# A change to a kernel

A Trainium2 kernel in raw Bass. Each change is traced through the code before it is run; then its result is given, and at the end why.

## The inputs

From the reference program:

~~~python
kernel_name = 'mk_gnn_preln_d2_gnn_r64_f3a61f'
~~~

The reference program's inputs, by name, type and shape:

~~~text
x: float32 [100000, 64]
src: int32 [50000]
dst: int32 [50000]
edge_attr_64: float32 [50000, 64]
edge_type_32: int32 [50000]
L0_gnn_W1: float32 [64, 128]
L0_gnn_b1: float32 [128]
L0_gnn_W2: float32 [128, 64]
L0_gnn_b2: float32 [64]
L1_gnn_relation_weight: float32 [32, 64, 64]
L1_gnn_res_w1: float32 [64, 64]
L1_gnn_res_w2: float32 [64, 64]
~~~

## The kernel

This version passes the check below. Parts that the changes do not touch are left out, as marked.

~~~python
import itertools
from contextlib import ExitStack
import concourse.bass as bass
from concourse import mybir
ALU = mybir.AluOpType
ACT = mybir.ActivationFunctionType
AX = mybir.AxisListType
F32 = mybir.dt.float32
F16 = mybir.dt.float16
I32 = mybir.dt.int32
P = 128
N = 100000
E = 50000
D = 64
HID = 128
R = 32
EPS = 1e-5
MM = 512
CB = 16
BROWS = P * CB
NB = -(-N // BROWS)
NPAD = NB * BROWS
BW = CB * D
TAIL_P = (N - (NB - 1) * BROWS) // CB
TAIL_SPLIT = TAIL_P // 16 * 16
TW = D + 2
KN = NB * CB
KE = 392
EFULL = E // KE
ETAIL = E - EFULL * KE
GT = 14
GE = KE // GT
EPAD = P * KE
ESPLIT = 112
GW = GT * D
SC = GT + 1
DW = D + 1
RG = 4
RW = 3 * D
PART_STEPS = (0, 8, 15, 20, 24, 28)
PARTS = len(PART_STEPS) - 1
PART_COLS = [(KE - GT * PART_STEPS[k + 1], KE - GT * PART_STEPS[k]) for k in range(PARTS)]
PART_TILES = [-(-(hi - lo + R - 1) // RG) * RG for lo, hi in PART_COLS]
PART_TILE0 = [sum(PART_TILES[:k]) for k in range(PARTS + 1)]
KS = PART_TILE0[PARTS]
KH = max(PART_TILES)
NJ = KS // RG
KEY_PAD = 1 << 20
SKIP = 1 << 20
SLOT_SKIP = 1 << 24
FAR = 1e30
TINY = 1e-30
OWN = 5
OWN_EARLY = 12
NBR = 10
QX = 5
Q_STEPS = NB + 3
Q_EARLY = 20
SUM2 = 4
SB = 3
ZW = 1668
ZN = KS * RW // ZW
def after(eng, sem, value):
    if value > 0:
        eng.wait_ge(sem, value)
class Steps:
    def __init__(self, eng, sem):
        self.eng, self.sem, self.n = eng, sem, 0
    def did(self, ins):
        ins.then_inc(self.sem, 1)
        self.n += 1
    def wait(self):
        self.eng.wait_ge(self.sem, self.n)
    def do(self, ins):
        self.did(ins)
        self.wait()
def build(nc, x, src, dst, eattr, etype, w1, b1, w2, b2, relw, rw1, rw2, out):
    with ExitStack() as ctx:
        def sb(name, shape, dt=F32):
            return ctx.enter_context(nc.sbuf_tensor(name, shape, dt))
        def sem(name):
            return ctx.enter_context(nc.semaphore(name))
        def ring(name, n=2):
            return [sem(f"{name}_{k}") for k in range(n)]
        def sems(prefix, names):
            return {k: sem(f"{prefix}_{k}") for k in names.split()}
        node_rows = nc.dram_tensor("input_and_place_by_node", (NPAD, TW), F32).ap()
        g1_t = nc.dram_tensor("g1_by_node_and_edge", (NPAD + EPAD, D), F32).ap()
        h_t = nc.dram_tensor("h_by_node_and_edge", (NPAD + EPAD, D), F32).ap()
# ... lines 90 to 96 stand in the diff
        spare = sb("spare", [P, 7 * P])
        diag, w1_sb, res_in, fix_two, fix_t, fix_hid = [spare[:, k * P:(k + 1) * P] for k in range(6)]
        first_row = sb("first_row", [P, P])
        carry = sb("carry", [P, P])
        w2_sb = sb("w2_sb", [P, D])
        b1_sb = sb("b1_sb", [P, 1])
        b2_sb = sb("b2_sb", [P, D])
        res_sb = sb("res_sb", [P, P])
        res1_sb = sb("res1_sb", [P, P])
        key = sb("key", [P, KE + 1])
        dsti = sb("dsti", [P, KE + 1], I32)
        dsafe = sb("dsafe", [P, KE], I32)
        src_i = sb("src_i", [P, KE], I32)
        same = sb("same", [P, KE + 1])
        goes_on = sb("goes_on", [P, KE])
        ends = sb("ends", [P, KE])
        dinv_e = sb("dinv_e", [P, KE])
        m_idx = sb("m_idx", [P, KE], I32)
        outi = sb("outi", [P, KE], I32)
        relf = sb("relf", [P, KE])
        pos = sb("pos", [P, KE])
        tmp_a = sb("tmp_a", [P, KE + 1])
        tmp_b = sb("tmp_b", [P, KE + 1])
        hm = sb("hm", [P, KE])
        onesk = sb("onesk", [P, KE])
        cnt = sb("cnt", [P, 6, R])
        cnti = sb("cnti", [P, 2, R], I32)
        lane_i = sb("lane_i", [P, 1], I32)
        lane_no = sb("lane_no", [P, 1])
        rel_no = sb("rel_no", [P, R])
        tile_reli = sb("tile_reli", [1, KS], I32)
        t_stat = sb("t_stat", [P, 2, 5, CB])
        q_stat = sb("q_stat", [P, 2, 5, CB])
        estat = sb("estat", [P, 2, 6, GT])
        fix_s = sb("fix_s", [P, 12])
        fix_i = sb("fix_i", [P, 1], I32)
        head_a = sb("head_a", [P, 1], I32)
        head_m = sb("head_m", [P, 1], I32)
        last_i = sb("last_i", [P, 1], I32)
        last_row = sb("last_row", [P, TW])
        smax = sb("smax", [P, 2])
        last_run = sb("last_run", [P, DW])
        hsum = sb("hsum", [P, DW])
        hs1 = sb("hs1", [P, DW])
        fix_row = sb("fix_row", [P, D])
        fix_x1 = sb("fix_x1", [P, D])
        fix_c = sb("fix_c", [P, D])
        fix_h = sb("fix_h", [P, D])
        fix_g1 = sb("fix_g1", [P, D])
        fix_out = sb("fix_out", [P, D])
        h_last = sb("h_last", [P, D])
        pause = sb("pause", [P, 2])
        arena = sb("arena", [P, KE * D])
        work = sb("work", [P, 17664])
        banks = ctx.enter_context(nc.psum_tensor("banks", [P, 8, MM], F32))
        def part(buffer, at, shape, dt=F32):
            n = 1
            for k in shape:
                n *= k
            words = buffer[:, at:at + (n + 1) // 2] if dt == F16 else buffer[:, at:at + n]
            words = words if dt == F32 else words.bitcast(dt)
            if len(shape) == 1:
                return words
            if len(shape) == 2:
                return words.rearrange("p (a b) -> p a b", b=shape[1])
            return words.rearrange("p (a b c) -> p a b c", b=shape[1], c=shape[2])
        tx = part(arena, 0, [3, BW])
        tsq = part(arena, 3 * BW, [BW])
        trows = part(arena, 4 * BW, [2, CB, TW])
        near = [part(arena, k * GT * TW, [GT, TW]) for k in range(6)]
        sum2 = part(arena, 0, [SUM2, GT, D])
        Q0 = 4 * BW + 2 * CB * TW
        iota_h = part(arena, Q0, [KN], F16)
        lo_hot = [part(arena, Q0 + KN // 2 + k * GT * P // 2, [GT, P], F16) for k in range(2)]
        hi_hot = part(arena, Q0 + KN // 2 + GT * P, [4, KN], F16)
# ... lines 172 to 180 left out
        before = part(arena, H0 + 6 * KN + NB, [NB])
# ... lines 182 to 223 left out
        tile_no = part(pos, 2 * P, [KH], F16)
        tile_rel = part(tmp_b, 2 * P, [KH], F16)
        perm = part(work, 0, [2, GT, RW])
        rel_sb = part(work, 5376, [R, P])
        slot_w = part(work, 9472, [SB, RG, RW])
# ... lines 229 to 250 left out
        slot_row = dsafe
# ... lines 252 to 278 left out
        Q = sems("q", "turned at h relu u g1 added x1 hn hturned ht o os out")
# ... lines 280 to 283 left out
        S = sems("e", "centered square var std self mat d1 run place a turned at h relu u g1")
# ... lines 285 to 292 left out
        C = sems("perm", "mat hs run hf")
        c_ef, c_hd, c_sent = ring("perm_features"), sem("perm_hd_loaded"), ring("perm_sent")
        rel = sems("rel", "turned ht tr z th q score")
        rel_in = ring("rel_loaded", SB)
        pick = sems("pick", "turned lanes spread hot found done")
        edge_steps = sem("edge_steps")
        f = sems("f", "mat weighed run share nb two masked summed turned t o os half out")
# ... lines 300 to 314 left out
        def all_landed(eng, signals, counts):
            for q, signal in enumerate(signals):
                eng.wait_ge(signal, counts[q] if isinstance(counts, list) else counts)
# ... lines 318 to 321 left out
        def step_part(s):
            return max(k for k in range(PARTS) if PART_STEPS[k] <= s)
# ... lines 324 to 329 left out
        def spread_work():
# ... lines 331 to 334 left out
            for s in range(GE + 1):
                room = 31.0
                while left and s > PART_STEPS[left[0][0] + 1] or left and s == GE:
# ... lines 338 to 348 left out
        def _(dve):
            v = nc.vector
            tt, ts, stt = v.tensor_tensor, v.tensor_scalar, v.scalar_tensor_tensor
            def link(ins, signal, n):
                ins.then_inc(signal, 1)
                dve.wait_ge(signal, n)
# ... lines 355 to 366 left out
            o.do(ts(dsafe[:], key[:, 0:KE], float(N - 1), None, ALU.min))
# ... lines 368 to 373 left out
            o.do(stt(out=hi_key[:], in0=hm[:].bitcast(I32), scalar=float(CB), in1=tmp_b[:, 0:KE].bitcast(I32), op0=ALU.mult, op1=ALU.add))
# ... lines 375 to 387 left out
            o.did(ts(last_i[:], key[:, KE - 1:KE], float(N - 1), None, ALU.min))
            o.wait()
            o.do(tt(tmp_b[:, 0:KE], goes_on[:], tmp_b[:, 0:KE], ALU.max))
            o.did(stt(out=outi[:], in0=tmp_b[:, 0:KE], scalar=float(SKIP), in1=key[:, 0:KE], op0=ALU.mult, op1=ALU.add))
            o.did(stt(out=fix_i[:], in0=fix_s[:, 0:1], scalar=float(SKIP), in1=key[:, 0:1], op0=ALU.mult, op1=ALU.add))
            o.did(stt(out=head_m[:], in0=fix_s[:, 3:4], scalar=-1.0, in1=head_a[:], op0=ALU.add, op1=ALU.add))
# ... lines 394 to 396 left out
            o.did(ts(head_a[:], head_m[:], -float(NPAD), None, ALU.add))
# ... lines 398 to 401 left out
            o.do(stt(out=carry[:], in0=first_row[:], scalar=key[:, KE - 1:KE], in1=upper[:], op0=ALU.is_equal, op1=ALU.mult))
# ... lines 403 to 442 left out
            o.do(stt(out=incl, in0=incl, scalar=float(NPAD - 1), in1=node_f, op0=ALU.add, op1=ALU.subtract))
# ... lines 444 to 451 left out
            o.did(v.tensor_copy(tile_no, iota_i[:, 0:KH]))
# ... lines 453 to 470 left out
            def t_rows(b):
# ... lines 472 to 477 left out
                stt(out=trows[:, b % 2, :, 0:D], in0=cols(tx[:, b % 3]), scalar=0.0, in1=wide(st[:, 4, :], CB),
# ... lines 479 to 505 left out
            def q_h_rows(b):
# ... lines 507 to 511 left out
                stt(out=cols(qh[:, b % 2]), in0=cols(qxc), scalar=0.0, in1=wide(st[:, 4, :], CB),
                    op0=ALU.max, op1=ALU.mult).then_inc(Q["hn"], 1)
            def leaky(to, of):
                return stt(out=to, in0=of, scalar=0.01, in1=of, op0=ALU.mult, op1=ALU.max)
            def q_result(b):
                dve.wait_ge(Q["os"], 2 * (b + 1))
# ... lines 518 to 551 left out
            def e_self(g):
# ... lines 553 to 556 left out
                stt(out=cols(eself), in0=cols(exd[:, g % 2]), scalar=0.0, in1=wide(st[:, 5, :], GT),
# ... lines 558 to 576 left out
                dve.wait_ge(S["d1"], 2 * (g + 1))
                v.tensor_tensor_scan(out=erun[:, q], data0=emat[:, q], data1=ed1[:, q], initial=0.0,
                                     op0=ALU.mult, op1=ALU.add).then_inc(S["run"], 1)
                e_self(g)
                if g < GE - 1:
                    e_centre(g + 1)
                dve.wait_ge(S["run"], g + 1)
                dve.wait_ge(S["self"], g + 1)
                after(dve, S["turned"], 2 * (g - 1))
                after(dve, e_a[q], 16 * (g // 2))
                a = cols(ea[:, q])
                oe.do(tt(a, by_column(erun[:, q])[:, 1:SC, :], cols(eself), ALU.add))
                tt(a, a, wide(dinv_e[:, group(g)], GT), ALU.mult).then_inc(S["a"], 1)
                if g > 0:
                    e_g1(g - 1)
                for r in range(g * R // GE, (g + 1) * R // GE):
                    count_edges(0, r)
            e_centre(0)
            for g in range(GE):
                step_e(g)
                for k in beside_e(g):
                    step_q(k)
            fo = Steps(dve, fix["ve"])
            fo.did(v.tensor_copy(last_run[:, 0:D], by_feature(erun[:, (GE - 1) % 2])[:, :, GT]))
            at_step["last run 0"] = fo.n
            dve.wait_ge(placed, 16)
            fo.did(v.tensor_copy(last_i[:], last_row[:, D:D + 1]))
            e_g1(GE - 1)
            dve.wait_ge(fix_in, 16)
            dve.wait_ge(fix["pe"], 1)
            fo.did(stt(out=fix_two[:, 0:D], in0=bank(0)[:, 0:D], scalar=fix_s[:, 7:8], in1=fix_row[:], op0=ALU.mult, op1=ALU.add))
            at_step["fix a"] = fo.n
            dve.wait_ge(fix["pe"], 4)
            fo.did(ts(fix_g1[:], bank(3)[:, 0:D], fix_s[:, 7:8], None, ALU.mult))
            at_step["fix g1"] = fo.n
            all_landed(dve, e_g1s, EDGE_ROWS)
            all_landed(dve, e_a, EDGE_ROWS)
            os = Steps(dve, sort)
            od = oe
            od.did(v.memset(erun[:, 1], 0.0))
            od.wait()
            def sort_starts(k):
                lo, hi = PART_COLS[k]
                dve.wait_ge(counted, (k + 1) * R)
                dve.wait_ge(prep_pe, 5 + k)
                os.did(ts(pos[:, 0:hi - lo], relf[:, lo:hi], float(R), float(SLOT_SKIP), ALU.is_equal, ALU.mult))
                totals, before = bank(7)[:, 384:384 + R], bank(7)[:, 384 + R:384 + 2 * R]
                os.do(v.tensor_copy(cnti[:, 0, :], totals))
                os.do(ts(cnti[:, 1, :], cnti[:, 0, :], P - 1, None, ALU.add))
                os.do(ts(cnti[:, 0, :], cnti[:, 1, :], 7, None, ALU.logical_shift_right))
                os.do(v.tensor_copy(cnt[:, 1, :], cnti[:, 0, :]))
                os.do(v.tensor_tensor_scan(out=cnt[:, 2, :], data0=onesk[:, 0:R], data1=cnt[:, 1, :],
                                           initial=0.0, op0=ALU.mult, op1=ALU.add))
                os.do(tt(cnt[:, 3, :], cnt[:, 2, :], cnt[:, 1, :], ALU.subtract))
                os.do(stt(out=cnt[:, 5, :], in0=cnt[:, 3, :], scalar=float(P), in1=before, op0=ALU.mult, op1=ALU.add))
                os.do(ts(cnt[:, 4, :], cnt[:, 5, :], -1.0, None, ALU.add))
                os.do(v.memset(tile_rel[0:1, :], 0.0))
            def tile_relation(k, r):
                n = PART_TILES[k]
                os.do(stt(out=tile_rel[0:1, 0:n], in0=tile_no[0:1, 0:n], scalar=cnt[0:1, 2, r:r + 1],
                          in1=tile_rel[0:1, 0:n], op0=ALU.is_ge, op1=ALU.add))
            def place(k, r):
                lo, hi = PART_COLS[k]
                at, one, run = pos[:, 0:hi - lo], tmp_b[:, 0:hi - lo], tmp_b[:, P:P + hi - lo]
                os.do(ts(one, relf[:, lo:hi], rel_no[:, r:r + 1], None, ALU.is_equal))
                os.do(v.tensor_tensor_scan(out=run, data0=onesk[:, 0:hi - lo], data1=one, initial=cnt[:, 4, r:r + 1],
                                           op0=ALU.mult, op1=ALU.add))
                os.do(tt(run, run, one, ALU.mult))
                os.do(tt(at, at, run, ALU.add))
                if r < R - 1:
                    tile_relation(k, r)
            def slots_found(k):
                lo, hi = PART_COLS[k]
                at, t0, n = pos[:, 0:hi - lo], PART_TILE0[k], PART_TILES[k]
                pos_i, lanes_i = tmp_b[:, 0:hi - lo].bitcast(I32), tmp_b[:, P:P + hi - lo].bitcast(I32)
                os.do(v.tensor_copy(pos_i, at))
# ... lines 653 to 659 stand in the diff
                os.did(v.tensor_copy(tile_reli[0:1, t0:t0 + n], tile_rel[0:1, 0:n]))
                os.wait()
                at_step[f"tiles {k}"] = os.n
            def d_centre(g):
                st = estat[:, g % 2]
                x1 = dx1[:, g % 2]
                dve.wait_ge(G["x1"], g + 1)
                od.do(v.tensor_reduce(st[:, 0, :], cols(x1), AX.X, ALU.add))
                od.do(ts(st[:, 1, :], st[:, 0, :], 1.0 / D, None, ALU.mult))
                tt(cols(dxc), cols(x1), wide(st[:, 1, :], GT), ALU.subtract).then_inc(S["centered"], 1)
            def d_variance(g):
                st = estat[:, g % 2]
                dve.wait_ge(S["square"], GE + g + 1)
                od.do(v.tensor_reduce(st[:, 0, :], cols(dsq), AX.X, ALU.add))
                ts(st[:, 2, :], st[:, 0, :], 1.0 / D, EPS, ALU.mult, ALU.add).then_inc(S["var"], 1)
            def d_h_rows(g):
                st = estat[:, g % 2]
                dve.wait_ge(S["std"], GE + g + 1)
                od.do(v.reciprocal(st[:, 4, :], st[:, 3, :]))
                after(dve, d_h[g % 2], 16 * (g // 2))
                stt(out=cols(dh[:, g % 2]), in0=cols(dxc), scalar=0.0, in1=wide(st[:, 4, :], GT),
                    op0=ALU.max, op1=ALU.mult).then_inc(G["h"], 1)
            def step_d(g):
                q = g % 2
                after(dve, G["run"], g)
                od.do(v.tensor_copy(by_feature(ed1[:, q])[:, :, 0], by_feature(erun[:, 1 - q])[:, :, GT]))
                dve.wait_ge(G["mat"], g + 1)
                dve.wait_ge(G["d1"], g + 1)
                v.tensor_tensor_scan(out=erun[:, q], data0=emat[:, q], data1=ed1[:, q], initial=0.0,
                                     op0=ALU.mult, op1=ALU.add).then_inc(G["run"], 1)
                if g > 0:
                    d_variance(g - 1)
                dve.wait_ge(G["run"], g + 1)
                dve.wait_ge(e_in[q], EDGE_ROWS + 32 * (g // 2 + 1))
                after(dve, d_x1[q], 16 * (g // 2))
                x1 = dx1[:, q]
                od.do(tt(cols(x1), by_column(erun[:, q])[:, 1:SC, :], cols(din[:, q]), ALU.add))
                od.do(tt(cols(x1), cols(x1), wide(dinv_e[:, group(g)], GT), ALU.mult))
                od.do(tt(x1, x1, dxd[:, q], ALU.add))
                tt(cols(x1), cols(x1), b2_over(GT), ALU.add).then_inc(G["x1"], 1)
                if g > 0:
                    d_h_rows(g - 1)
                d_centre(g)
                if g == 0:
                    sort_starts(0)
                for r in range(g * R // GE, (g + 1) * R // GE):
                    place(0, r)
            for g in range(GE):
                step_d(g)
                for k in beside_d(g):
                    step_q(k)
            fo.did(v.tensor_copy(last_run[:, 0:D], by_feature(erun[:, (GE - 1) % 2])[:, :, GT]))
            at_step["last run 1"] = fo.n
            d_variance(GE - 1)
            d_h_rows(GE - 1)
            dve.wait_ge(fix_in, 32)
            dve.wait_ge(fix["pe"], 5)
            fo.do(stt(out=fix_x1[:], in0=bank(0)[:, 0:D], scalar=fix_s[:, 7:8], in1=fix_row[:], op0=ALU.mult, op1=ALU.add))
            fo.do(v.tensor_reduce(fix_s[:, 9:10], fix_x1[:], AX.X, ALU.add))
            fo.do(ts(fix_s[:, 9:10], fix_s[:, 9:10], 1.0 / D, None, ALU.mult))
            fo.do(ts(fix_c[:], fix_x1[:], fix_s[:, 9:10], None, ALU.subtract))
            fo.do(tt(fix_q, fix_c[:], fix_c[:], ALU.mult))
            fo.do(v.tensor_reduce(fix_s[:, 9:10], fix_q, AX.X, ALU.add))
            fo.do(ts(fix_s[:, 10:11], fix_s[:, 9:10], 1.0 / D, EPS, ALU.mult, ALU.add))
            at_step["fix variance"] = fo.n
            dve.wait_ge(fix["act"], 3)
            fo.do(v.reciprocal(fix_s[:, 9:10], fix_s[:, 11:12]))
            fo.did(ts(fix_h[:], fix_c[:], 0.0, fix_s[:, 9:10], ALU.max, ALU.mult))
            at_step["fix h"] = fo.n
            slots_found(0)
            all_landed(dve, d_h, EDGE_ROWS)
            nodes_done(dve)
            oc = oe
            oc.do(v.memset(rel_sb, 0.0))
            at_step["zero"] = oc.n
            oc.did(v.memset(by_feature(pmat)[:, :, GT:SC], 0.0))
# ... lines 736 to 777 left out
            def scores_picked(k, i):
                dve.wait_ge(pick["found"], i + 1)
                n = PART_TILES[k]
                for c in range(2):
                    t = 2 * i_column(k, i) + c
                    after(dve, pick["done"], 2 * i + c)
                    stt(out=picked[:, 0:n], in0=tile_no[:, 0:n], scalar=tile_of[:, t:t + 1], in1=bank(5 + i % 2 * 2)[:, c * KH:c * KH + n],
# ... lines 785 to 794 left out
            def sort_next(s, lo, hi, of):
# ... lines 796 to 798 left out
                first, steps = PART_STEPS[k - 1], PART_STEPS[k] - PART_STEPS[k - 1] - 2
                n = s - first - 1
                if n == -1:
                    for r in range(lo * R // of, hi * R // of):
                        count_edges(k, r)
                if 0 <= n < steps:
                    r0, r1 = n * R // steps, (n + 1) * R // steps
                    for r in range(r0 + lo * (r1 - r0) // of, r0 + hi * (r1 - r0) // of):
                        place(k, r)
                if n == steps - 1 and hi == of:
                    slots_found(k)
            def follow(s):
                n = sum(hi - lo for _, _, lo, hi in work_at[s])
                done = 0
                if s < GE and step_part(s) + 1 < PARTS and s - 1 in PART_STEPS:
# ... lines 814 to 848 left out
            for n, k in enumerate((0, KE - 1)):
                o.did(ts(seen[:, 0:P], last_keys, key[:, k:k + 1], -1.0, ALU.is_equal, ALU.add))
                o.do(ts(seen[:, P:2 * P], first_row[:], key[:, k:k + 1], -1.0, ALU.is_equal, ALU.add))
                o.do(stt(out=seen, in0=seen, scalar=FAR, in1=bank(6)[:, P:3 * P], op0=ALU.mult, op1=ALU.add))
# ... lines 853 to 859 left out
            of = oe
            of.did(v.memset(fmat.rearrange("p (f t) -> p f t", t=SC)[:, :, 0:1], 0.0))
            of.did(v.memset(frun[:, 1], 0.0))
            of.wait()
            at_step["f mat"] = of.n
            def f_post(g):
                q = g % 2
                dve.wait_ge(f["os"], 4 * (g + 1))
                of.do(leaky(flk.rearrange("p k f -> p (k f)"), flk.rearrange("p k f -> p (k f)")))
# ... lines 869 to 871 left out
            def step_f(g):
                q = g % 2
                if g < GE:
# ... lines 875 to 877 left out
                    of.did(v.tensor_copy(fd1.rearrange("p (f t) -> p f t", t=SC)[:, :, 0],
                                         frun[:, 1 - q].rearrange("p (f t) -> p f t", t=SC)[:, :, GT]))
                    of.did(v.tensor_copy(fd1[:, D * SC + 1:FW], weights))
                    of.wait()
# ... lines 882 to 888 left out
                    of.do(ts(st[:, 0, :], run[:, D * SC + 1:FW], TINY, None, ALU.max))
# ... lines 890 to 918 left out
            at_step["fix out"] = fo.n
        def node_block(table, b, lo=0, hi=P):
            at = b * BROWS
            return table[at + lo * CB:at + hi * CB, :].rearrange("(p c) f -> p (c f)", c=CB)
        def edge_group(table, g):
            return table.rearrange("(p t) f -> p (t f)", p=P)[:, g * GW:(g + 1) * GW]
        def features_here(s):
            n = 0
            for k in range(s % 2, s + 1, 2):
                n += 48 if (GE - 1 - k) * GT < ETAIL else 32
            return n
        g1d_t, hd_t = g1_t[NPAD:NPAD + EPAD, :], h_t[NPAD:NPAD + EPAD, :]
        @block.sync
        def _(sp):
            def load(to, of, signal):
                sp.dma_start(to, of).then_inc(signal, 16)
            def load_edges(tile, vec, signal):
                full = vec[0:EFULL * KE].rearrange("(p t) -> p t", t=KE)
                load(tile[0:ESPLIT, 0:KE], full[0:ESPLIT, :], signal)
                load(tile[ESPLIT:EFULL, 0:KE], full[ESPLIT:EFULL, :], signal)
                load(tile[EFULL:P, 0:ETAIL], vec[EFULL * KE:E].unsqueeze(0), signal)
            sp.wait_ge(filled, 1)
            load_edges(dsti, dst, dst_here)
            later = dst[KE:EFULL * KE].rearrange("(p t) -> p t", t=KE)
            load(dsti[0:ESPLIT, KE:KE + 1], later[0:ESPLIT, 0:1], dst_here)
            load(dsti[ESPLIT:EFULL - 1, KE:KE + 1], later[ESPLIT:EFULL - 1, 0:1], dst_here)
            load(dsti[EFULL - 1:EFULL, KE:KE + 1], dst[EFULL * KE:EFULL * KE + 1].unsqueeze(0), dst_here)
            def load_x(b):
                after(sp, T["h"], 2 * (b - 2))
                for lo, hi in ((0, TAIL_SPLIT), (TAIL_SPLIT, TAIL_P)) if b == NB - 1 else ((0, P),):
                    load(tx[lo:hi, b % 3, :], node_block(x, b, lo, hi), t_in[b % 3])
            load_x(0)
            load_x(1)
            sp.wait_ge(filled, 6)
            load_edges(src_i, src, loaded)
            load_edges(eti, etype, loaded)
            load(w1_sb[0:D, :], w1, loaded)
            load(w1_sb[D:P, :], w1, loaded)
            load(w2_sb[:], w2, loaded)
            load(b1_sb[:], b1.unsqueeze(1), loaded)
            load(b2_sb[:], b2.partition_broadcast(P), loaded)
            load(res_in[0:D, 0:D], rw1, loaded)
            load(res_in[D:P, D:P], rw2, loaded)
            load(fix_two[0:D, 0:D], rw1, loaded)
            load(fix_two[D:P, D:P], rw1, loaded)
            def own_after(turn):
                return [g for g in range(OWN_EARLY, GE) if 7 + 5 * (g - OWN_EARLY) // 2 == turn]
            def step_t(b):
                if 1 <= b <= NB:
                    sp.wait_ge(T["h"], 2 * b)
                    load(node_block(node_rows, b - 1), trows[:, (b - 1) % 2].rearrange("p c w -> p (c w)"), t_out[(b - 1) % 2])
                if b + 2 < NB:
                    load_x(b + 2)
                for g in own_after(b):
                    keep_own(g)
                if b >= 4:
                    sp.wait_ge(Q["g1"], 2 * (b - 3))
                    load(node_block(g1_t, b - 4), qg1[:, (b - 4) % 2], q_g1[(b - 4) % 2])
            def load_q(b):
                after(sp, Q["added"], b - 1)
                after(sp, Q["out"], b - QX + 1)
                load(qg1_in[:, b % 2], node_block(g1_t, b), q_in[b % 3])
                for lo, hi in ((0, TAIL_SPLIT), (TAIL_SPLIT, TAIL_P)) if b == NB - 1 else ((0, P),):
                    load(qx[lo:hi, b % QX, :], node_block(x, b, lo, hi), q_in[b % 3])
            def keep_own(g):
                sp.wait_ge(own_got[g % OWN], 16 * GT * (g // OWN + 1))
                load(edge_group(xd_t, g), own[:, g % OWN], own_kept[g % OWN])
            def step_q(k):
                if k + 2 < NB:
                    load_q(k + 2)
                if 1 <= k <= NB:
                    sp.wait_ge(Q["hn"], k)
                    load(node_block(h_t, k - 1), qh[:, (k - 1) % 2], q_h[(k - 1) % 2])
                if k >= 3:
                    b = k - 3
# ... lines 994 to 1000 stand in the diff
                    load(lanes[:, k * ZW:(k + 1) * ZW], zero, zeroed)
                keep_own(g)
            for b in range(NB + 4):
                step_t(b)
            all_landed(sp, q_g1, ROWS_STORED)
            all_landed(sp, own_kept, OWN_KEPT)
            sp.wait_ge(zeroed, 16 * ZN)
            def load_xd(g):
                after(sp, S["self"], g - 1)
                load(exd[:, g % 2], edge_group(xd_t, g), e_in[g % 2])
            def keep_g1(g):
                sp.wait_ge(S["g1"], 2 * (g + 1))
                load(edge_group(g1d_t, g), eg1[:, g % 2], e_g1s[g % 2])
            load_xd(0)
            load_xd(1)
            load_q(0)
            load_q(1)
            for g in range(GE):
                if g + 2 < GE:
                    load_xd(g + 2)
                sp.wait_ge(S["a"], g + 1)
                load(edge_group(a_t, g), ea[:, g % 2], e_a[g % 2])
                if g > 0:
                    keep_g1(g - 1)
                for k in beside_e(g):
                    step_q(k)
            keep_g1(GE - 1)
            def load_d(g):
                after(sp, G["x1"], g - 1)
                load(din[:, g % 2], edge_group(g1d_t, g), e_in[g % 2])
                load(dxd[:, g % 2], edge_group(xd_t, g), e_in[g % 2])
            def keep_h(g):
                sp.wait_ge(G["h"], g + 1)
                load(edge_group(hd_t, g), dh[:, g % 2], d_h[g % 2])
            all_landed(sp, e_g1s, EDGE_ROWS)
            all_landed(sp, e_a, EDGE_ROWS)
            sp.wait_ge(fix["sent"], 16)
            load_d(0)
            load_d(1)
            for g in range(GE):
                if g + 2 < GE:
                    load_d(g + 2)
                sp.wait_ge(G["x1"], g + 1)
                load(edge_group(x1d_t, g), dx1[:, g % 2], d_x1[g % 2])
                if g > 0:
                    keep_h(g - 1)
                for k in beside_d(g):
                    step_q(k)
            keep_h(GE - 1)
            by_edge = eattr[0:EFULL * KE, :].rearrange("(p t) f -> p t f", t=KE)
            def load_features(s):
                g, q = GE - 1 - s, s % 2
                after(sp, c_sent[q], 16 * GT * (s // 2))
                for lo, hi in ((0, ESPLIT), (ESPLIT, EFULL)):
                    load(perm[lo:hi, q, :, 0:D], by_edge[lo:hi, g * GT:(g + 1) * GT, :], c_ef[q])
                left = min(GT, ETAIL - g * GT)
                if left > 0:
                    at = EFULL * KE + g * GT
                    load(perm[EFULL:P, q, 0:left, 0:D], eattr[at:at + left, :].unsqueeze(0), c_ef[q])
            def load_hd(s):
                after(sp, C["run"], s)
                load(phd, edge_group(hd_t, GE - 1 - s), c_hd)
            nodes_done(sp)
            load_features(0)
            load_features(1)
            all_landed(sp, d_h, EDGE_ROWS)
            sp.wait_ge(fix["sent"], 32)
            load_hd(0)
            sp.wait_ge(edge_steps, at_step["zero"])
# ... lines 1070 to 1076 stand in the diff
            def load_tiles(s, first):
                for kind, k, lo, hi in work_at[s]:
                    if kind == "score":
                        if lo == 0 and first:
                            for q in range(2):
                                sp.wait_ge(c_sent[q], 16 * GT * len(range(q, PART_STEPS[k + 1], 2)))
                        for j in range(lo, min(lo + SB, hi)) if first else range(lo + SB, hi):
                            load_slots(PART_TILE0[k] // RG + j)
            for s in range(GE):
                if s > 0:
                    load_tiles(s - 1, True)
                if s + 1 < GE:
                    load_hd(s + 1)
                if s > 0:
                    load_tiles(s - 1, False)
                if s + 2 < GE:
                    load_features(s + 2)
            for s in (GE - 1, GE):
                load_tiles(s, True)
                load_tiles(s, False)
            def load_f(g):
                after(sp, f["two"], 2 * (g - 1))
                load(fhd[:, g % 2], edge_group(hd_t, g), f_in[g % 2])
                after(sp, f["out"], g - 1)
                load(fx1[:, g % 2], edge_group(x1d_t, g), f_in[g % 2])
            all_landed(sp, d_x1, EDGE_ROWS)
            sp.wait_ge(rel["score"], NJ)
            for g in range(GE):
                load_f(g)
        @block.gpsimd
        def _(pool):
            pool.iota(iota_i, pattern=[[1, KN]], base=0, channel_multiplier=0).then_inc(consts, 1)
            pool.iota(node_i, pattern=[[BROWS, NB], [1, CB]], base=0, channel_multiplier=CB).then_inc(consts, 1)
            pool.iota(lane_i[:], pattern=[[1, 1]], base=0, channel_multiplier=1).then_inc(consts, 1)
            pool.iota(head_a[:], pattern=[[1, 1]], base=NPAD, channel_multiplier=KE).then_inc(consts, 1)
            pool.wait_ge(filled, 6)
            pool.affine_select(out=ident[:], in_=ones[:], compare_op=ALU.is_equal, fill=0.0, base=0,
                               pattern=[[1, P]], channel_multiplier=-1).then_inc(consts, 1)
            pool.affine_select(out=upper[:], in_=ones[:], compare_op=ALU.is_gt, fill=0.0, base=0,
                               pattern=[[1, P]], channel_multiplier=-1).then_inc(consts, 1)
            def scatter(table, idx, of, bound, signal):
# ... lines 1118 to 1123 stand in the diff
            rests = itertools.count(7)
            def gather_slowly(to, table, idx, signal):
# ... lines 1126 to 1133 stand in the diff
            for g in range(GE):
                after(pool, own_kept[g % OWN], 16 * (g // OWN))
                for k in range(GT):
                    t = g * GT + k
                    gather_slowly(own[:, g % OWN, k * D:(k + 1) * D], x, dsafe[:, t:t + 1], own_got[g % OWN])
            all_landed(pool, t_out, ROWS_STORED)
            pool.wait_ge(T["flat"], NB)
            gather(last_row[:], node_rows, last_i[:, 0:1], placed)
            pool.wait_ge(loaded, 16 * N_LOADS)
            for g in range(GE):
                if g == 6:
                    all_landed(pool, own_kept, OWN_KEPT)
                after(pool, S["d1"], 2 * (g - NBR + 1))
                after(pool, S["place"], g - NBR + 1)
                for k in range(GT):
                    t = g * GT + k
                    gather_slowly(near[g % NBR][:, k, :], node_rows, src_i[:, t:t + 1], near_got[g % NBR])
            all_landed(pool, e_a, EDGE_ROWS)
            gather(fix_row[:], a_t, head_a[:, 0:1], fix_in)
            all_landed(pool, e_g1s, EDGE_ROWS)
            pool.wait_ge(fix["ve"], at_step["fix g1"])
            scatter(g1_t, head_m[:, 0:1], fix_g1[:], NPAD + EPAD - 1, fix["sent"])
            pool.wait_ge(S["d1"], 2 * GE)
            pool.wait_ge(S["place"], GE)
            all_landed(pool, q_g1, ROWS_STORED)
            pool.wait_ge(fix["sent"], 16)
            for g in range(GE):
                after(pool, G["d1"], g - SUM2 + 1)
                for k in range(GT):
                    t = g * GT + k
                    gather_slowly(sum2[:, g % SUM2, k, :], g1_t, m_idx[:, t:t + 1], sum2_got[g % SUM2])
            all_landed(pool, d_x1, EDGE_ROWS)
            gather(fix_row[:], x1d_t, head_a[:, 0:1], fix_in)
            all_landed(pool, d_h, EDGE_ROWS)
            pool.wait_ge(fix["ve"], at_step["fix h"])
            scatter(h_t, head_m[:, 0:1], fix_h[:], NPAD + EPAD - 1, fix["sent"])
            all_landed(pool, q_h, ROWS_STORED)
            all_landed(pool, q_out, OUT_STORED)
            pool.wait_ge(fix["sent"], 32)
            gather(h_last[:], h_t, last_i[:, 0:1], fix["sent"])
            def get_neighbours(s):
                g = GE - 1 - s
                for k in range(GT):
                    t = g * GT + k
                    (gather_slowly if s - 2 > PART_STEPS[1] else gather)(arena[:, t * D:(t + 1) * D], h_t, m_idx[:, t:t + 1],
                                                                         nbr_got[s % 3])
            def send_rows(s):
                g, q = GE - 1 - s, s % 2
                pool.wait_ge(c_ef[q], features_here(s))
                pool.wait_ge(C["hs"], s + 1)
# ... lines 1184 to 1191 stand in the diff
            for s in range(GE):
                if s in PART_STEPS:
                    pool.wait_ge(sort, at_step[f"slot rows {step_part(s)}"])
                send_rows(s)
                if s + 3 < GE:
                    get_neighbours(s + 3)
            for g in range(GE):
                pool.wait_ge(f["out"], g + 1)
                for k in range(GT):
                    t = g * GT + k
                    scatter(out, outi[:, t:t + 1], fout[:, g % 2, k * D:(k + 1) * D], N - 1, f_sent[g % 2])
            pool.wait_ge(fix["ve"], at_step["fix out"])
            scatter(out, fix_i[:, 0:1], fix_out[:], N - 1, fix["sent"])
            all_landed(pool, f_sent, SENT)
            pool.wait_ge(fix["sent"], 16 * 4)
        @block.scalar
        def _(act):
            copy, activation = nc.scalar.copy, nc.scalar.activation
            act.wait_ge(prep, at_step["degrees"])
            activation(tmp_b[:, 0:KE], tmp_a[:, 0:KE], ACT.Sqrt).then_inc(prep_act, 1)
            activation(fix_s[:, 8:9], fix_s[:, 6:7], ACT.Sqrt).then_inc(prep_act, 1)
            act.wait_ge(prep, at_step["node degrees"])
            activation(root, root, ACT.Sqrt).then_inc(prep_act, 1)
            def step_t(b):
                if 1 <= b <= NB:
                    st = t_stat[:, (b - 1) % 2]
                    act.wait_ge(T["var"], b)
                    activation(st[:, 3, :], st[:, 2, :], ACT.Sqrt).then_inc(T["std"], 1)
                if 2 <= b < NB + 2:
                    t_flat(b - 2)
                if b < NB:
                    act.wait_ge(T["centered"], b + 1)
                    activation(tsq, tx[:, b % 3], ACT.Square).then_inc(T["square"], 1)
            def t_flat(b):
                act.wait_ge(T["h"], 2 * (b + 1))
                after(act, Q["turned"], 2 * (b - 2))
                copy(cols(qh0[:, b % 3]), trows[:, b % 2, :, 0:D]).then_inc(T["flat"], 1)
            QN = 2 * NB
            def q_turned(n):
                act.wait_ge(Q["turned"], n + 1)
                after(act, Q["h"], n - 1)
                copy(qat[:, n % 2], bank(0)).then_inc(Q["at"], 1)
            def q_hidden(n):
                act.wait_ge(Q["h"], n + 1)
                after(act, Q["u"], n - 1)
                activation(qhid[:, n % 2], bank(2, 2), ACT.Relu, bias=b1_sb[:, 0:1]).then_inc(Q["relu"], 1)
            def q_g1_rows(n):
                b, at = n // 2, slice(n % 2 * MM, n % 2 * MM + MM)
                act.wait_ge(Q["u"], n + 1)
                after(act, q_g1[b % 2], 16 * (b // 2))
                copy(qg1[:, b % 2, at], bank(4 + n % 2)).then_inc(Q["g1"], 1)
            def q_h_turned(n):
                act.wait_ge(Q["hturned"], n + 1)
                after(act, Q["o"], n - 1)
                copy(qht[:, n % 2], bank(1)).then_inc(Q["ht"], 1)
            def q_o_rows(n):
                b, at = n // 2, slice(n % 2 * MM, n % 2 * MM + MM)
                act.wait_ge(Q["o"], n + 1)
                after(act, Q["out"], b - 1)
                copy(qlk[:, b % 2, at], bank(4 + n % 2)).then_inc(Q["os"], 1)
            def q_root(b):
                st = q_stat[:, b % 2]
                act.wait_ge(T["var"], NB + b + 1)
                activation(st[:, 3, :], st[:, 2, :], ACT.Sqrt).then_inc(T["std"], 1)
            def q_square(b):
                act.wait_ge(T["centered"], NB + b + 1)
                activation(qsq, qxc, ACT.Square).then_inc(T["square"], 1)
            def halves(k):
                for n in (2 * k, 2 * k + 1):
                    if n + 1 < QN:
                        q_turned(n + 1)
                    if n < QN:
                        q_hidden(n)
                    if 0 <= n - 1 < QN:
                        q_g1_rows(n - 1)
# ... lines 1267 to 1352 left out
            def c_rows(s):
                g, q = GE - 1 - s, s % 2
                after(act, c_sent[q], 16 * GT * (s // 2))
                act.wait_ge(nbr_got[s % 3], 16 * GT * (s // 3 + 1))
                copy(perm[:, q, :, D:2 * D], cols(arena[:, g * GW:(g + 1) * GW])).then_inc(C["hs"], 1)
                act.wait_ge(C["run"], s + 1)
                copy(perm[:, q, :, 2 * D:RW], by_column(prun[:, q])[:, 0:GT, :]).then_inc(C["hf"], 1)
# ... lines 1360 to 1374 left out
            def follow(s):
                for kind, k, lo, hi in work_at[s]:
                    if kind == "score":
                        rel_some(PART_TILE0[k] // RG + lo, PART_TILE0[k] // RG + hi)
                    elif lo == 0:
                        n = PART_COLS[k][1] - PART_COLS[k][0]
                        act.wait_ge(pick["turned"], k + 1)
                        copy(lanes_t[0:n, :], bank(6)[0:n, 0:P]).then_inc(pick["lanes"], 1)
# ... lines 1383 to 1403 left out
            def f_rows(g, c):
# ... lines 1405 to 1407 left out
                copy(flk[:, 4 * c:4 * c + w, :].rearrange("p k f -> p (k f)"), bank(2 + c)[:, 0:w * P]).then_inc(f["os"], 1)
# ... lines 1409 to 1446 left out
        def _(pe):
# ... lines 1448 to 1494 left out
            def q_residual(n):
                pe.wait_ge(Q["ht"], n + 1)
                after(pe, Q["os"], n - 1)
# ... lines 1498 to 1567 left out
            pe.wait_ge(Q["os"], QN)
            carried(0, D, 1)
            def rel_turn(j):
                pe.wait_ge(rel_in[j % SB], 16 * (j // SB + 1))
                after(pe, rel["ht"], j - 1)
                for k in range(RG):
                    ins = transpose(bank(j % 2)[:, k * P:(k + 1) * P], slot_w[:, j % SB, k, D:RW], ident[:])
                ins.then_inc(rel["turned"], 1)
            number_regs = [pe.alloc_register(f"tile_relation_{k}") for k in range(RG)]
            def rel_project(j):
# ... lines 1578 to 1583 left out
                for k in range(RG):
                    at, w = slice(k * P, (k + 1) * P), bass.ds(number[k] * P, P)
# ... lines 1586 to 1612 left out
            def pick_some(k, lo, hi):
                first, (at, end) = pair_of(k, lo), PART_COLS[k]
                if lo == 0:
                    after(pe, pick["hot"], first)
                    transpose(bank(6)[0:end - at, 0:P], relf[:, at:end], ident[:]).then_inc(pick["turned"], 1)
                    pe.wait_ge(pick["lanes"], k + 1)
# ... lines 1619 to 1625 left out
            for s in range(GE + 1):
# ... lines 1627 to 1633 left out
                if s < GE and s in PART_STEPS and step_part(s) + 1 < PARTS:
# ... lines 1635 to 1648 left out
            def f_residual(g, c):
                n = 4 * g + c
                pe.wait_ge(f["t"], n + 1)
                after(pe, f["os"], n - 3)
# ... lines 1653 to 1676 left out
def kernel(**inputs):
# ... lines 1678 to 1683 left out
    for name in _INS:
        a = _np.ascontiguousarray(inputs[name])
        arrays[f"in_{name}"] = a
        args.append(nc.dram_tensor(f"in_{name}", a.shape, _mybir.dt.from_np(a.dtype), kind="ExternalInput").ap())
    args.append(nc.dram_tensor("result", (N, D), F32, kind="ExternalOutput").ap())
    build(nc, *args)
    return _run(nc, [arrays], core_ids=[0]).results[0]["result"]
~~~

## The check

Each version is built for the chip and then run in the instruction-level simulator with its race detector on. The run must end, and the outputs must be finite and agree with the reference within bounds. A version can fail by a data race, a semaphore race, a deadlock, NaN or inf, wrong values, a read of memory that it has not written, or a refusal by the build. The simulator fills memory that was never written with NaN and refuses most reads of bytes that still belong to an earlier tile.

## Change 1, to the kernel above

~~~diff
--- before.py
+++ after.py
@@ -90,7 +90,7 @@
         xd_t = nc.dram_tensor("x_of_destination", (EPAD, D), F32).ap()
         a_t = nc.dram_tensor("layer_input_of_destination", (EPAD, D), F32).ap()
         x1d_t = nc.dram_tensor("x1_of_destination", (EPAD, D), F32).ap()
-        slot_t = nc.dram_tensor("slot_rows", (P * KS, RW), F32).ap()
+        slot_t = nc.dram_tensor("slot_rows", (P * KS + 1, RW), F32).ap()
         ident = sb("ident", [P, P])
         upper = sb("upper", [P, P])
         ones = sb("ones", [P, P])
@@ -653,7 +653,7 @@
                 os.do(ts(lanes_i, pos_i, P - 1, None, ALU.bitwise_and))
                 os.do(ts(pos_i, pos_i, 7, None, ALU.logical_shift_right))
                 os.do(stt(out=slot_row[:, lo:hi], in0=lanes_i, scalar=float(KS), in1=pos_i, op0=ALU.mult, op1=ALU.add))
-                os.did(ts(slot_row[:, lo:hi], slot_row[:, lo:hi], float(t0), None, ALU.add))
+                os.did(ts(slot_row[:, lo:hi], slot_row[:, lo:hi], float(t0), float(P * KS), ALU.add, ALU.min))
                 at_step[f"slot rows {k}"] = os.n
                 os.did(v.tensor_copy(tile_of[:, lo:hi], pos_i))
                 os.did(v.tensor_copy(relf[:, lo:hi], lanes_i))
@@ -994,7 +994,7 @@
                     sp.wait_ge(Q["out"], b + 1)
                     for lo, hi in ((0, TAIL_SPLIT), (TAIL_SPLIT, TAIL_P)) if b == NB - 1 else ((0, P),):
                         load(node_block(out, b, lo, hi), qout[lo:hi, b % 2], q_out[b % 2])
-            lanes = slot_t.rearrange("(l s) w -> l (s w)", l=P)
+            lanes = slot_t[0:P * KS, :].rearrange("(l s) w -> l (s w)", l=P)
             sp.wait_ge(filled, 7)
             for g in range(OWN_EARLY):
                 for k in range(g * ZN // OWN_EARLY, (g + 1) * ZN // OWN_EARLY):
@@ -1070,7 +1070,7 @@
             relations = relw.rearrange("r d e -> d r e")
             load(rel_sb[0:D, :, 0:D], relations, loaded)
             load(rel_sb[D:P, :, D:P], relations, loaded)
-            slots = slot_t.rearrange("(l s) w -> l s w", l=P)
+            slots = slot_t[0:P * KS, :].rearrange("(l s) w -> l s w", l=P)
             def load_slots(j):
                 after(sp, rel["z"], j - SB + 1)
                 load(slot_w[:, j % SB], slots[:, j * RG:(j + 1) * RG, :], rel_in[j % SB])
@@ -1118,6 +1118,9 @@
                 pool.indirect_dma_start(out=table[:, :], out_offset=bass.IndirectOffsetOnAxis(ap=idx, axis=0),
                                         in_=of, in_offset=None, bounds_check=bound,
                                         oob_is_err=False).then_inc(signal, 16)
+            def scatter_all(table, idx, of, signal):
+                pool.indirect_dma_start(out=table[:, :], out_offset=bass.IndirectOffsetOnAxis(ap=idx, axis=0),
+                                        in_=of, in_offset=None).then_inc(signal, 16)
             def gather(to, table, idx, signal):
                 pool.indirect_dma_start(out=to, out_offset=None, in_=table[:, :],
                                         in_offset=bass.IndirectOffsetOnAxis(ap=idx, axis=0)).then_inc(signal, 16)
@@ -1126,8 +1129,8 @@
                 gather(to, table, idx, signal)
                 pool.memset(pause[:], 0.0).then_inc(consts, 1)
                 pool.wait_ge(consts, next(rests))
-            def scatter_slowly(table, idx, of, bound, signal):
-                scatter(table, idx, of, bound, signal)
+            def scatter_slowly(table, idx, of, signal):
+                scatter_all(table, idx, of, signal)
                 pool.memset(pause[:], 0.0).then_inc(consts, 1)
                 pool.wait_ge(consts, next(rests))
             pool.wait_ge(prep, at_step["safe destinations"])
@@ -1184,8 +1187,8 @@
                 pool.wait_ge(C["hf"], s + 1)
                 for k in range(GT):
                     t = g * GT + k
-                    (scatter_slowly if s > PART_STEPS[1] else scatter)(slot_t, slot_row[:, t:t + 1], perm[:, q, k, :],
-                                                                       P * KS - 1, c_sent[q])
+                    (scatter_slowly if s > PART_STEPS[1] else scatter_all)(slot_t, slot_row[:, t:t + 1], perm[:, q, k, :],
+                                                                           c_sent[q])
             for s in range(3):
                 get_neighbours(s)
             pool.wait_ge(zeroed, 16 * ZN)
~~~

### Trace

1. The diff, in order:
   - `slot_t` grows from `P * KS` rows to `P * KS + 1` rows of `RW` words in DRAM.
   - In `slots_found(k)`, the `+ t0` on `slot_row[:, lo:hi]` gains a second operation, `ALU.min` with `float(P * KS)`.
   - `lanes`, the zeroing view, is taken over `slot_t[0:P * KS, :]`.
   - `slots`, the view for `load_slots`, takes the same slice.
   - `scatter_all` is new: an indirect DMA with no `bounds_check` and no `oob_is_err=False`.
   - `scatter_slowly` loses `bound` and calls `scatter_all`.
   - `send_rows` calls the new pair on `slot_t`, with signal `c_sent[q]`.

2. Sizes. `PART_STEPS = (0, 8, 15, 20, 24, 28)` and `GT = 14` give part widths 112, 98, 70, 56, 56. `PART_TILES` rounds width + 31 up to a multiple of 4: 144, 132, 104, 88, 88. `KS` is 556, `P * KS` is 71168, and `NJ` is 139. The last row of the enlarged table is row 71168. `RW` is 192, so the extra row costs 768 bytes of DRAM and nothing in SBUF.

3. Do the two sliced views still divide? Both keep 71168 rows, and `(l s)` with `l=128` gives s = 556. `ZN = 556 * 192 / 1668 = 64`, so `lanes` is still covered by 64 chunks of 1668 words. `slots[:, j * 4:(j + 1) * 4, :]` ends at 556 for j = 138. The zeroing and the loads touch the same bytes as before. Row 71168 is neither zeroed nor loaded, so no reader meets it unwritten.

4. Is the new arithmetic legal and exact? `ts(..., float(t0), float(P * KS), ALU.add, ALU.min)` runs on an int32 SBUF tile with two fp32 immediates. The Trainium skill's VectorE page says integers are exact below 2^24, and every value here is below that. The instruction remains a single `os.did`, so the count stored in `at_step[f"slot rows {k}"]` does not move, and the Pool wait on `sort` is unchanged. The preceding `os.do` finishes before the in-place read.

5. Are real edges changed by the minimum? For a real edge, lane is 0..127 and tile within the part is 0..n-1. The largest index is 127 * 556 + 468 + 87 = 71167, when `t0` is 468 and n is 88. The minimum with 71168 leaves it alone, so valid destinations keep their values.

6. What do skipped edges become? `sort_starts` writes `pos = (relf == R) * SLOT_SKIP`, which is 16777216 where `relf` is 32. In `place`, `one` is zero for such an edge at every r of 0..31, so nothing is added. In `slots_found`, `lanes_i = 16777216 & 127 = 0` and `pos_i = 16777216 >> 7 = 131072`. Thus `slot_row = 0 * 556 + 131072 + t0`. Before the change this exceeded the bound 71167 and the row was dropped. After it, the minimum makes it exactly 71168. Every skipped edge of every part now names one row.

7. Can an index still leave the table without the explicit `bounds_check`? The range is 0..71168 and the table has 71169 rows. The question of an out-of-bounds access closes on these numbers.

8. How many edges are skipped, and where? `EFULL = 50000 // 392 = 127` and `ETAIL = 50000 - 49784 = 216`. Partition 127 holds 216 edges, so its columns 216..391 are padding, 176 columns. The line that fills `relf` for them is left out; the only role the printed code gives to the value R is this skip, and `RELF == R` has no other meaning in `sort_starts`. Within one column only partition 127 is padding, so a single scatter does not duplicate the row within itself on this account.

9. Which scatters write row 71168? `send_rows(s)` uses `g = GE - 1 - s`, GE = 28.
   - s = 0: g = 27, t = 378..391, all 14 columns are padding in partition 127.
   - s = 1: t = 364..377, again 14.
   - s = 11: g = 16, t = 224..237, 14.
   - s = 12: g = 15, t = 210..223, columns 216..223, 8.
   - s = 27: t = 0..13, none.

   Total 12 * 14 + 8 = 176 DMAs, each writing 768 bytes to the same row from different source columns `perm[127, q, k, :]`.

10. Is anything ordering them? For s = 0 the loop issues 14 `scatter_all` calls in a row, and each only does `.then_inc(signal, 16)` on `c_sent[0]`. No `wait_ge` stands between k and k + 1. `s > PART_STEPS[1]` selects `scatter_slowly` only from s = 9. Even there the wait is on `consts`, raised by `pool.memset(pause[:], 0.0)`, an instruction on Pool and not the DMA's own completion. `c_sent[q]` is awaited by ScalarE in `c_rows` with `16 * GT * (s // 2)` and by SP in `load_features`, which separate step s from s - 2 but not the 14 within a step, nor step s from s - 1.

11. Could the common Pool queue order them? The Trainium skill's page on DMA states, under "Two DMAs through the same engine are not ordered", that a later descriptor's completion does not show an earlier write has finished, and that nothing orders DMAs across the 16 engines; the completion semaphore is the ordering available. Columns 378 and 379 therefore make two unordered writes of row 71168.

12. Did the former code contain the same overlap? Its skipped rows were dropped at the bound, and valid slots are unique because `run` gives each edge its own position. It also let `load_slots` of one part read while scatters of a later part were in flight, on other rows. A detector that passed that must judge indirect accesses by real rows or leave them out; in the first case the new overlap shows.

13. Do values suffer? Row 71168 is outside `slots`, so whichever write lands last never reaches `slot_w`. The `c_sent` totals still advance by 16 per scatter, so no wait changes. Features loaded into `perm` for partition 127 start only when `left > 0`, so the dump row may hold stale contents in its first 64 words, but nothing reads it.

14. Weighing. Shapes, indices, counts and outputs hold. The one fault is the many unordered writes to `slot_t` row 71168, beginning with the first two scatters at s = 0 on every schedule. The forecast is a reported data race in DRAM; the remaining doubt is whether the detector follows indirect destinations, in which case harmless garbage would go through.

Verdict before the run: it fails with a data race (chance of passing: 30 in 100).

### Result

The version failed with a data race.

~~~text
RaceCondition: Single-core race (core 0)
WRITE(slot_rows) without proper synchronization with prior op WRITE(slot_rows) that updates perm_sent_0 to 16, but this WRITE only waited on perm_sent_0 >= 0. Both are SDMA packets (numbered per (queue, engine) ring, over the whole run, in the order their producers registered them): prior is packet #1224 on SWDGE queue 0 (qPoolDynamic) engine 15; current is packet #1225 on SWDGE queue 0 (qPoolDynamic) engine 15: same ring (engine 15), but no packet from #1224 up to (not including) #1225 carries DMB or WB, and a bit on the later packet itself orders nothing before it. Remedy: DMB or WB on the e [cut]
Prior Instruction I-18525 :  PL DMACopy out=[dt.float32@slot_rows_set:[[192, 71169], [1, 192]]] in=[dt.float32@work_set:[[17664, 128], [1, 192]], dt.int32@dsafe_set+378:[[392, 128], [1, 1]], R[Pool_last_index_18523]] queue=qPoolDynamic mode=Copy oob_is_err=True cce_op=AluOpType.bypass single_packet=False ant_dge_precooked=False  update:S[perm_sent_0]+=16
Current Instruction I-18528 :  PL DMACopy out=[dt.float32@slot_rows_set:[[192, 71169], [1, 192]]] in=[dt.float32@work_set+192:[[17664, 128], [1, 192]], dt.int32@dsafe_set+379:[[392, 128], [1, 1]], R[Pool_last_index_18526]] queue=qPoolDynamic mode=Copy oob_is_err=True cce_op=AluOpType.bypass single_packet=False ant_dge_precooked=False  update:S[perm_sent_0]+=16
~~~

## Trying a fix

Steps 9 to 11 found this. Packets #1224 and #1225, from I-18525 (`dsafe_set+378`) and I-18528 (`+379`), both write row 71168 of `slot_rows` with only `perm_sent_0 >= 0` waited on. A repair must give each padded column its own spare row.

~~~diff
--- before.py
+++ after.py
@@ -91,5 +91,5 @@
         a_t = nc.dram_tensor("layer_input_of_destination", (EPAD, D), F32).ap()
         x1d_t = nc.dram_tensor("x1_of_destination", (EPAD, D), F32).ap()
-        slot_t = nc.dram_tensor("slot_rows", (P * KS + 1, RW), F32).ap()
+        slot_t = nc.dram_tensor("slot_rows", (P * KS + KE, RW), F32).ap()
         ident = sb("ident", [P, P])
         upper = sb("upper", [P, P])
@@ -654,6 +654,6 @@
                 os.do(ts(pos_i, pos_i, 7, None, ALU.logical_shift_right))
                 os.do(stt(out=slot_row[:, lo:hi], in0=lanes_i, scalar=float(KS), in1=pos_i, op0=ALU.mult, op1=ALU.add))
-                os.did(ts(slot_row[:, lo:hi], slot_row[:, lo:hi], float(t0), float(P * KS), ALU.add, ALU.min))
-                at_step[f"slot rows {k}"] = os.n
+                od.do(ts(slot_row[:, lo:hi], slot_row[:, lo:hi], float(t0), None, ALU.add))
+                od.do(stt(out=slot_row[:, lo:hi], in0=tile_no[:, 0:hi - lo], scalar=float(P * KS + lo), in1=slot_row[:, lo:hi], op0=ALU.add, op1=ALU.min))
                 os.did(v.tensor_copy(tile_of[:, lo:hi], pos_i))
                 os.did(v.tensor_copy(relf[:, lo:hi], lanes_i))
@@ -661,4 +661,5 @@
                 os.wait()
                 at_step[f"tiles {k}"] = os.n
+                at_step[f"slot rows {k}"] = at_step[f"tiles {k}"]
             def d_centre(g):
                 st = estat[:, g % 2]
~~~

Padded column t now goes to row 71168 + t, at most 71559 in a table of 71560, while real rows stay at or below 71167. VectorE waits for both new steps on `edge_steps` before it issues the copies counted on `sort`, and Pool waits for the last of those. The risk is a left-out line that fixes a count of either semaphore, or two padded edges in one column; both look unlikely. Chance of passing: 84 in 100.

The patched version passed the check.

The run confirms that distinct spare rows remove the race; the patched version was not run on a chip. The patch cures the overlap and keeps the scatters without an explicit `bounds_check`. It costs 391 more table rows, one more VectorE instruction per part, and slightly more order than needed: the Pool wait for `slot rows` now also covers the three copies up to `tiles`. One padded edge per column rests on the left-out fill of `relf`. The sentence before the patch that a repair "must" give each padded column its own row was too strong: a wait on the full completion count of `perm_sent` between scatters to one row would also order their writes, and the former `bounds_check` avoided them.

## Why change 1 failed

The rule that decides the case stands in the Trainium skill's page on DMA, and the message applies it to two packets of one ring: a later write is not ordered after an earlier write there, and across engines nothing is ordered. A wait on the completion semaphore would order them; the message also names a DMB or WB bit, which that page says is set inside the descriptor generators. Before the change `bounds_check` with `oob_is_err=False` dropped these rows, so no spare row was written.

On a chip the writes would be equally unordered, but `slots` stops at `P * KS` and nothing reads row 71168, so by the code the output is unharmed (not run).

The trace in hindsight. The forecast was right. Steps 9 to 11 decided it, and the row, the 176 scatters and the missing wait all recount correctly.

Step 8 rested on the left-out lines that fill `relf`. Step 13's remark that the dump row "may hold stale contents" also rests on unseen writes to `work`. The result settles the doubt of steps 12 and 14: the detector does follow indirect destinations. The patched version, with distinct spare rows, shows that it tells rows apart.

To carry over. When dropped out-of-bounds scatter rows are redirected to a spare row, count how many scatters can be in flight to that row and look for a wait on the DMA's own semaphore between them, even if nothing reads the row.
